# A change to a kernel

A Trainium2 kernel in Tile for eight cores. Each change is traced through the code before it is run; then its result is given, and at the end why.

## The inputs

From the reference program:

~~~python
kernel_name = 'mk_prb_d1_jaxref_r8_fd708a'
_drawn_inputs = setup_float32
def setup_float32(seed: int=0):
    np.random.seed(seed)
    _w = jnp.asarray
    def _L0_attn_setup():
        import jax, jax.numpy as jnp
        import numpy as np
        N_HEADS = 16
        LOCAL_WINDOW = 64
        ROPE_BASE = 10000.0
        def _rotate_half(x):
            x1 = x[..., 0::2]
            x2 = x[..., 1::2]
            return jnp.stack((-x2, x1), axis=-1).reshape(x.shape)
        def _rope_cache(T, hd, dtype):
            half = hd // 2
            inv_freq = 1.0 / ROPE_BASE ** (jnp.arange(half, dtype=dtype) / half)
            t = jnp.arange(T, dtype=dtype)
            freqs = t[:, None] * inv_freq[None, :]
            cos = jnp.repeat(jnp.cos(freqs), 2, axis=-1)
            sin = jnp.repeat(jnp.sin(freqs), 2, axis=-1)
            return (cos, sin)
        key = jax.random.key(0)
        k1, k2, k3, k4 = jax.random.split(key, 4)
        B, T, C = (2, 256, 128)
        x = jax.random.normal(k1, (B, T, C), dtype=jnp.float32)
        Wqkv = jax.random.normal(k2, (3 * C, C), dtype=jnp.float32) * 0.02
        Wproj = jax.random.normal(k3, (C, C), dtype=jnp.float32) * 0.02
        bproj = jax.random.normal(k4, (C,), dtype=jnp.float32) * 0.02
        return {'x': x, 'Wqkv': Wqkv, 'Wproj': Wproj, 'bproj': bproj}
    _L0_attn_in = _L0_attn_setup()
    def _L0_ffn_setup():
        import jax, jax.numpy as jnp
        import numpy as np
        NUM_EXPERTS = 8
        TOP_K = 2
        D = 128
        H = 4 * D
        B, S = (4, 256)
        key = jax.random.key(0)
        ks = jax.random.split(key, 8)
        s = 0.02
        return {'x': jax.random.normal(ks[0], (B, S, D), dtype=jnp.float32), 'gate_w': jax.random.normal(ks[1], (NUM_EXPERTS, D), dtype=jnp.float32) * s, 'gate_b': jnp.zeros((NUM_EXPERTS,), dtype=jnp.float32), 'w1': jax.random.normal(ks[2], (NUM_EXPERTS, D, H), dtype=jnp.float32) * s, 'b1': jnp.zeros((NUM_EXPERTS, H), dtype=jnp.float32), 'w2': jax.random.normal(ks[3], (NUM_EXPERTS, H, D), dtype=jnp.float32) * s, 'b2': jnp.zeros((NUM_EXPERTS, D), dtype=jnp.float32)}
    _L0_ffn_in = _L0_ffn_setup()
    _d = {'L0_attn_x': _L0_attn_in['x'], 'L0_attn_Wqkv': _L0_attn_in['Wqkv'], 'L0_attn_Wproj': _L0_attn_in['Wproj'], 'L0_attn_bproj': _L0_attn_in['bproj'], 'L0_ffn_gate_w': _L0_ffn_in['gate_w'], 'L0_ffn_gate_b': _L0_ffn_in['gate_b'], 'L0_ffn_w1': _L0_ffn_in['w1'], 'L0_ffn_b1': _L0_ffn_in['b1'], 'L0_ffn_w2': _L0_ffn_in['w2'], 'L0_ffn_b2': _L0_ffn_in['b2']}
    _x0 = _d['L0_attn_x']
    _d['L0_attn_x'] = jax.random.normal(jax.random.fold_in(jax.random.key(0), 1), (32, 256, 128), dtype=_x0.dtype)
    del _x0
    return _d
def setup_float32(seed=0):
    import zlib
    import numpy as np
    out = dict(_drawn_inputs(seed))
    spreads = {'L0_ffn_gate_b': (0.0, 0.1), 'L0_ffn_b1': (0.0, 0.48), 'L0_ffn_b2': (0.0, 0.1)}
    factors = {'L0_attn_Wqkv': 6.39, 'L0_attn_Wproj': 6.27, 'L0_attn_bproj': 2.773}
    for name, (base, spread) in spreads.items():
        noise = np.random.default_rng([zlib.crc32(name.encode()), seed]).standard_normal(out[name].shape)
        drawn = base * np.exp(spread * noise) if base else spread * noise
        out[name] = jnp.asarray(drawn.astype(out[name].dtype))
    for name, factor in factors.items():
        out[name] = (out[name] * factor).astype(out[name].dtype)
    return out
def setup_inputs():
    return {k: jnp.asarray(v).astype(jnp.bfloat16) for k, v in setup_float32(0).items()}
~~~

## The kernel

This version passes the check below.

~~~python
import numpy as np
import ml_dtypes
import concourse.bass as bass
from concourse import mybir
F32 = mybir.dt.float32
BF = mybir.dt.bfloat16
U32 = mybir.dt.uint32
ACT = mybir.ActivationFunctionType
OP = mybir.AluOpType
AX = mybir.AxisListType
NB = 4
T = 256
C = 128
TOK = NB * T
E = 8
NEG = -30000.0
PE_T = mybir.EngineType.PE
def input_shard_spec():
    return {"L0_attn_x": (("core_a", "core_b", "hbm"), None, None)}
def _constants():
    p = np.arange(128)
    ident = np.eye(128)
    R = np.zeros((128, 128))
    for i in range(64):
        R[2 * i, 2 * i + 1] = -1.0
        R[2 * i + 1, 2 * i] = 1.0
    rot = R.T
    headm = [np.diag(((p // 8) % 4 == c).astype(float)) for c in range(4)]
    center = ident - 1.0 / 128
    id32 = (p[:, None] % 32 == np.arange(32)[None, :]).astype(float)
    q = np.arange(96)
    k = (p % 32)[:, None]
    pat = np.where((q[None] >= k) & (q[None] <= k + 64), 0.0, NEG)
    mask0 = np.concatenate([pat] * 4, 1)
    mask1 = np.concatenate([pat, pat, pat[:, :64], pat[:, :32]], 1)
    bdones = (np.arange(32)[None, :] // 8 == (p // 32)[:, None]).astype(float)
    sel8 = np.zeros((128, E * 128))
    for e in range(E):
        sel8[e, e * 128:(e + 1) * 128] = 1.0 / 128
    ones = np.ones((128, 128))
    parts = dict(ident=ident, rot=rot, hm=np.concatenate(headm, 1), center=center, id32=id32,
                 mask0=mask0, mask1=mask1, bdones=bdones, ones=ones, sel8=sel8)
    off, o = {}, 0
    for n, a in parts.items():
        off[n] = (o, a.shape[1])
        o += a.shape[1]
    cb = np.concatenate(list(parts.values()), 1).astype(ml_dtypes.bfloat16)
    hd = 8
    half = hd // 2
    inv = 1.0 / 10000.0 ** (np.arange(half) / half)
    fr = np.arange(T)[:, None] * inv[None]
    cos = np.repeat(np.cos(fr), 2, -1)
    sin = np.repeat(np.sin(fr), 2, -1)
    cosT = np.tile(cos.T, (16, 1))
    sinT = np.tile(sin.T, (16, 1))
    io = np.tile(np.arange(8.0), 8)[None].repeat(128, 0)
    cf = np.concatenate([cosT, sinT, io], 1).astype(np.float32)
    return cb, off, cf
def kernel(tc, ins, outs):
    nc = tc.nc
    cb_np, off, cf_np = _constants()
    cb_d = nc.inline_tensor(cb_np, "cbf")
    cf_d = nc.inline_tensor(cf_np, "cff")
    out = outs[0]
    x, wqkv, wproj, bproj = (ins["L0_attn_" + n] for n in ("x", "Wqkv", "Wproj", "bproj"))
    gw, gb, w1, b1, w2, b2 = (ins["L0_ffn_" + n] for n in ("gate_w", "gate_b", "w1", "b1", "w2", "b2"))
    from contextlib import ExitStack
    with ExitStack() as st:
        sb = st.enter_context(tc.sbuf_pool(name="sb", bufs=1))
        wk = st.enter_context(tc.sbuf_pool(name="wk", bufs=3))
        ps = st.enter_context(tc.psum_pool(name="ps", bufs=2))
        nc.scalar.preload_act_table_set("natural_log_exp_and_others")
        cb = sb.tile([128, cb_np.shape[1]], BF, name="cb")
        cf = sb.tile([128, cf_np.shape[1]], F32, name="cf")
        xs = sb.tile([128, NB, 2, C], BF, name="xs")
        wq = sb.tile([128, 3, C], BF, name="wq")
        wp = sb.tile([128, C], BF, name="wp")
        b2p = sb.tile([9, C], BF, name="b2p")
        gws = sb.tile([8, C], BF, name="gws")
        gbs = sb.tile([1, E], BF, name="gbs")
        w1r = sb.tile([128, E, 512], BF, name="w1r")
        b1s = sb.tile([8, 512], BF, name="b1s")
        w2s = sb.tile([128, E, 4, C], BF, name="w2s")
        for b in range(NB):
            nc.sync.dma_start(xs[:, b], x[b].rearrange("(p i) c -> p i c", i=2))
        nc.scalar.dma_start(wq[:], wqkv.rearrange("(s o) c -> o s c", s=3))
        nc.scalar.dma_start(cb[:], cb_d[:, :])
        nc.scalar.dma_start(cf[:], cf_d[:, :])
        nc.sync.dma_start(gws[:], gw[:, :])
        nc.sync.dma_start(gbs[:], gb[:].unsqueeze(0))
        nc.sync.dma_start(wp[:], wproj[:, :])
        nc.sync.dma_start(b2p[0:8, :], b2[:, :])
        nc.sync.dma_start(b2p[8:9, :], bproj[:].unsqueeze(0))
        nc.gpsimd.dma_start(b1s[:], b1[:, :])
        nc.gpsimd.dma_start(w1r[:], w1.rearrange("e d h -> d e h"))
        nc.gpsimd.dma_start(w2s[:], w2.rearrange("e (p ch) d -> p e ch d", ch=4))
        def cst(n, lo=None, hi=None, rows=slice(0, 128)):
            o, w = off[n]
            lo = 0 if lo is None else lo
            hi = w if hi is None else hi
            return cb[rows, o + lo:o + hi]
        def bank(tag="ms", name="msb"):
            return ps.tile([128, 512], F32, tag=tag, name=name)
        mm = nc.tensor.matmul
        wqT = sb.tile([128, 2, 2, C], BF, name="wqT")
        pw = bank()
        o_id = off["ident"][0]
        for s in range(2):
            mm(pw[:, s * 256:(s + 1) * 256], wq[:, s], cb[:, o_id:o_id + 256], start=True, stop=True)
        nc.vector.tensor_copy(wqT[:].rearrange("p s r o -> p (s r o)"), pw[:])
        wvT = sb.tile([128, 4, C], BF, name="wvT")
        pw = bank()
        mm(pw[:], wq[:, 2], cst("hm"), start=True, stop=True)
        nc.scalar.copy(wvT[:].rearrange("p s o -> p (s o)"), pw[:])
        wpT = sb.tile([128, C], BF, name="wpT")
        gwT = sb.tile([128, E], BF, name="gwT")
        pw = bank()
        mm(pw[:, 0:128], wp[:], cst("ident"), start=True, stop=True)
        mm(pw[:, 128:136], gws[:], cst("ident", 0, 8, slice(0, 8)), start=True, stop=True)
        nc.scalar.copy(wpT[:], pw[:, 0:128])
        nc.scalar.copy(gwT[:], pw[:, 128:136])
        st6 = sb.tile([128, 8, 6], F32, name="st6")
        mv = sb.tile([128, 8, 2], F32, name="mv")
        for b in range(NB):
            for i in range(2):
                t = b * 2 + i
                nc.vector.bn_stats(st6[:, t], xs[:, b, i])
                nc.vector.bn_aggr(mv[:, t], st6[:, t:t + 1])
        rstd = sb.tile([128, 8], F32, name="rstd")
        lv = sb.tile([128, 8], F32, name="lv")
        eps = sb.tile([128, 1], F32, name="eps")
        nc.vector.memset(eps[:], 1e-5)
        nc.scalar.activation(lv[:], mv[:, :, 1], ACT.Ln, bias=eps[:])
        nc.scalar.activation(rstd[:], lv[:], ACT.Exp, scale=-0.5)
        xn = sb.tile([128, 8, C], BF, name="xn")
        xnT = sb.tile([128, NB, 128, 2], BF, name="xnT")
        x1T = sb.tile([128, NB, 128, 2], BF, name="x1T")
        for hf in range(2):
            pt = ps.tile([128, 4, 128], BF, tag="ms", name="pt")
            for tt in range(4):
                t = hf * 4 + tt
                nc.vector.tensor_scalar(xn[:, t], xs[:, t // 2, t % 2], mv[:, t, 0:1], rstd[:, t:t + 1],
                                        op0=OP.subtract, op1=OP.mult)
                nc.tensor.transpose(pt[:, tt], xn[:, t], cst("ident"))
            nc.vector.tensor_copy(xnT[:, 2 * hf:2 * hf + 2].rearrange("c b p i -> c b i p"),
                                  pt[:].rearrange("c (b i) p -> c b i p", i=2))
        xnTf = xnT[:].rearrange("c b p i -> c (b p i)")
        x1Tf = x1T[:].rearrange("c b p i -> c (b p i)")
        nc.vector.tensor_scalar(x1Tf, xnTf, 1.0, None, op0=OP.add)
        qT = sb.tile([128, TOK], BF, name="qT")
        kT = sb.tile([128, TOK], BF, name="kT")
        km = sb.tile([128, 4, TOK], BF, name="km")
        hmask = sb.tile([128, 4], F32, name="hmask")
        for c in range(4):
            o = off["hm"][0] + 128 * c
            nc.vector.tensor_reduce(hmask[:, c:c + 1], cb[:, o:o + 128], op=OP.max, axis=AX.X)
        cosb = cf[:, 0:256].unsqueeze(1).to_broadcast([128, 2, 256])
        sinb = cf[:, 256:512].unsqueeze(1).to_broadcast([128, 2, 256])
        for hf in range(2):
            sl = slice(512 * hf, 512 * hf + 512)
            for s, dst in ((1, kT), (0, qT)):
                p0 = bank("sc0", "p0")
                p1 = bank("sc1", "p1")
                mm(p0[:], wqT[:, s, 0], xnTf[:, sl], start=True, stop=True)
                mm(p1[:], wqT[:, s, 1], xnTf[:, sl], start=True, stop=True)
                t0 = wk.tile([128, 512], BF, name="t0")
                t1 = wk.tile([128, 512], BF, name="t1")
                nc.vector.tensor_tensor(t0[:].rearrange("p (a t) -> p a t", a=2), p0[:].rearrange("p (a t) -> p a t", a=2), cosb, op=OP.mult)
                nc.vector.tensor_tensor(t1[:].rearrange("p (a t) -> p a t", a=2), p1[:].rearrange("p (a t) -> p a t", a=2), sinb, op=OP.mult)
                nc.vector.tensor_tensor(dst[:, sl], t0[:], t1[:], op=OP.add)
                if s == 1:
                    for c in range(4):
                        nc.vector.tensor_scalar(km[:, c, sl], kT[:, sl], hmask[:, c:c + 1], None, op0=OP.mult)
        vbd = sb.tile([128, 32, C], BF, name="vbd")
        for j in range(8):
            pv = bank()
            for kk in range(4):
                kb = 4 * j + kk
                for c in range(4):
                    mm(pv[32 * c:32 * c + 32, 128 * kk:128 * kk + 128], xnTf[:, 32 * kb:32 * kb + 32], wvT[:, c],
                       start=True, stop=True, skip_group_check=True)
            nc.scalar.copy(vbd[:, 4 * j:4 * j + 4].rearrange("p k o -> p (k o)"), pv[:])
        w9 = sb.tile([128, 8, 9], F32, name="w9")
        g8 = sb.tile([128, 8, E], F32, name="g8")
        pg = bank()
        for t in range(8):
            mm(pg[:, 8 * t:8 * t + 8], xnT[:, t // 2, :, t % 2], gwT[:], start=True, stop=False)
            mm(pg[:, 8 * t:8 * t + 8], cst("ones", rows=slice(0, 1)), gbs[:], start=False, stop=True)
        nc.vector.tensor_copy(g8[:].rearrange("p t e -> p (t e)"), pg[:, 0:64])
        m8 = sb.tile([128, 8, 8], F32, name="m8")
        i8 = sb.tile([128, 8, 8], U32, name="i8")
        for t in range(8):
            nc.vector.max(m8[:, t], g8[:, t])
            nc.vector.max_index(i8[:, t], m8[:, t], g8[:, t])
        i2 = sb.tile([128, 2, 8], F32, name="i2")
        nc.vector.tensor_copy(i2[:], i8[:, :, 0:2].rearrange("p t k -> p k t"))
        dd = sb.tile([128, 8], F32, name="dd")
        ww = sb.tile([128, 2, 8], F32, name="ww")
        nc.vector.tensor_tensor(dd[:], m8[:, :, 1], m8[:, :, 0], op=OP.subtract)
        ed = sb.tile([128, 8], F32, name="ed")
        nc.scalar.activation(ed[:], dd[:], ACT.Exp)
        den2 = sb.tile([128, 8], F32, name="den2")
        nc.vector.tensor_scalar(den2[:], ed[:], 1.0, None, op0=OP.add)
        nc.vector.reciprocal(ww[:, 0], den2[:])
        nc.vector.tensor_tensor(ww[:, 1], ww[:, 0], ed[:], op=OP.mult)
        io8 = cf[:, 512:576].rearrange("p (t e) -> p t e", e=8)
        eq = [sb.tile([128, 8, E], F32, name=f"eq{k}") for k in range(2)]
        for k in range(2):
            nc.vector.tensor_tensor(eq[k][:], io8, i2[:, k].unsqueeze(2).to_broadcast([128, 8, E]), op=OP.is_equal)
            nc.vector.tensor_tensor(eq[k][:], eq[k][:], ww[:, k].unsqueeze(2).to_broadcast([128, 8, E]), op=OP.mult)
        nc.vector.memset(w9[:, :, 8:9], 1.0)
        nc.vector.tensor_tensor(w9[:, :, 0:8], eq[0][:], eq[1][:], op=OP.add)
        w9b = sb.tile([128, 8, 9], BF, name="w9b")
        nc.vector.tensor_copy(w9b[:], w9[:])
        w9T = sb.tile([9, 8, 128], BF, name="w9T")
        pwt = ps.tile([128, 8, 128], BF, tag="ms", name="pwt")
        for t in range(8):
            nc.tensor.transpose(pwt[0:9, t], w9b[:, t], cst("ident"))
        nc.vector.tensor_copy(w9T[:], pwt[0:9])
        w1s = sb.tile([128, E, 4, 128], BF, name="w1s")
        for e in range(E):
            pw = bank()
            mm(pw[:], cst("center"), w1r[:, e], start=True, stop=False)
            mm(pw[:], cst("sel8", e * 128, e * 128 + 128, slice(0, 8)), b1s[:], start=False, stop=True)
            nc.scalar.copy(w1s[:, e].rearrange("d ch p -> d p ch"), pw[:].rearrange("d (p ch) -> d p ch", ch=4))
        yT = sb.tile([128, TOK], BF, name="yT")
        acc = sb.tile([128, 8, C], F32, name="acc")
        scale = float(1.0 / np.sqrt(8.0))
        nosync = mybir.DependencyInfo(mybir.DependencyClass.NoSync, mybir.DependencyReason.DATA)
        for b in range(NB):
            av = bank("av", "av")
            for hf in range(2):
                wd = [min(96, T - 32 * (4 * hf + kk)) for kk in range(4)]
                of = [sum(wd[:kk]) for kk in range(4)]
                W = sum(wd)
                for gp in range(2):
                    sc = [bank(f"sc{gl}", f"sc{gl}") for gl in range(2)]
                    P = wk.tile([128, 2, 384], BF, name="P")
                    for gl in range(2):
                        g = 2 * gp + gl
                        gr = slice(32 * g, 32 * g + 32)
                        for c in range(4):
                            cr = slice(32 * c, 32 * c + 32)
                            mm(sc[gl][cr, 0:W], cst("id32", rows=gr), cst(f"mask{hf}", rows=gr), start=True, stop=False, skip_group_check=True)
                            for kk in range(4):
                                kb = 4 * hf + kk
                                t0 = b * T + 32 * kb
                                mm(sc[gl][cr, of[kk]:of[kk] + wd[kk]], km[gr, c, t0:t0 + 32], qT[gr, t0:t0 + wd[kk]],
                                   start=False, stop=(kk == 3), skip_group_check=True)
                        nc.scalar.activation(P[:, gl, 0:W], sc[gl][:, 0:W], ACT.Exp, scale=scale)
                    for gl in range(2):
                        g = 2 * gp + gl
                        gr = slice(32 * g, 32 * g + 32)
                        for kk in range(4):
                            kb = 4 * hf + kk
                            rhs = P[:, gl, of[kk]:of[kk] + wd[kk]]
                            first = kb == 0
                            a = mm(av[gr, 32 * kb:32 * kb + wd[kk]], vbd[:, b * 8 + kb, gr], rhs, start=first, stop=(kb == 7), skip_group_check=True)
                            d = mm(av[gr, 256 + 32 * kb:256 + 32 * kb + wd[kk]], cst("bdones"), rhs, start=False, stop=(kb == 7), skip_group_check=True)
                            if first:
                                tc.add_manual_dep(d.ins, a.ins.name, nosync, reason="bank bits")
            ld = wk.tile([128, T], F32, name="ld")
            rd = wk.tile([128, T], F32, name="rd")
            nc.scalar.activation(ld[:], av[:, 256:512], ACT.Ln)
            nc.scalar.activation(rd[:], ld[:], ACT.Exp, scale=-1.0)
            nc.vector.tensor_tensor(yT[:, b * T:(b + 1) * T], av[:, 0:256], rd[:], op=OP.mult)
        yTv = yT[:].rearrange("h (b p i) -> h b p i", b=NB, i=2)
        for hf in range(2):
            pb = bank()
            for tt in range(4):
                t = hf * 4 + tt
                mm(pb[:, 128 * tt:128 * tt + 128], yTv[:, t // 2, :, t % 2], wpT[:], start=True, stop=False)
                mm(pb[:, 128 * tt:128 * tt + 128], w9T[:, t], b2p[:], start=False, stop=True)
            nc.vector.tensor_tensor(acc[:, 4 * hf:4 * hf + 4].rearrange("p t c -> p (t c)"), pb[:],
                                    xs[:, 2 * hf:2 * hf + 2].rearrange("p b i c -> p (b i c)"), op=OP.add)
        ob = sb.tile([128, 8, C], BF, name="ob")
        for hf in range(2):
            for e in range(E):
                hs = wk.tile([128, 4, 512], BF, name="hs")
                for ch in range(4):
                    ph = bank(f"sc{ch % 2}", "ph")
                    mm(ph[:], w1s[:, e, ch], x1Tf[:, 512 * hf:512 * hf + 512], start=True, stop=True)
                    nc.scalar.activation(hs[:, ch], ph[:], ACT.Gelu)
                hv = hs[:].rearrange("h ch (b p i) -> h ch b p i", b=2, i=2)
                pd = bank("av", "pd")
                for tt in range(4):
                    for ch in range(4):
                        mm(pd[:, 128 * tt:128 * tt + 128], hv[:, ch, tt // 2, :, tt % 2], w2s[:, e, ch], start=(ch == 0), stop=(ch == 3))
                for tt in range(4):
                    t = 4 * hf + tt
                    dst = ob if e == E - 1 else acc
                    nc.vector.scalar_tensor_tensor(dst[:, t], pd[:, 128 * tt:128 * tt + 128], w9[:, t, e:e + 1], acc[:, t], op0=OP.mult, op1=OP.add)
        ev = sb.tile([128, 8, 1024], BF, name="ev")
        with tc.collective(replica_groups=[list(range(8))], shared_outs=[ev[:]], sems=1) as cc:
            (recv,) = cc.sems
            cc.remote_dma_broadcast_einops(ev[:], ob[:].rearrange("p t c -> p (t c)"), remote_sem=recv, repeat="R p f -> S p R f")
            cc.wait_inc(recv, 16, acquire=[ev[:]])
        for r in range(8):
            nc.sync.dma_start(out[r * NB:(r + 1) * NB].rearrange("b (p i) c -> p b (i c)", i=2),
                              ev[:, r].rearrange("p (b f) -> p b f", b=NB))
~~~

## The check

Each version is built for the chip and then run in the instruction-level simulator with its race detector on. The run must end, and the outputs must be finite and agree with the reference within bounds. A version can fail by a data race, a semaphore race, a deadlock, NaN or inf, wrong values, a read of memory that it has not written, or a refusal by the build. The simulator fills memory that was never written with NaN and refuses most reads of bytes that still belong to an earlier tile. Tile gives a tile its slot at its first write; tiles of one tag take their slots in the order in which the code first writes them, while other ready work may be reordered; a deadlock over slots is found when the kernel is built.

## Change 1, to the kernel above

~~~diff
--- before.py
+++ after.py
@@ -13,7 +13,7 @@
 C = 128
 TOK = NB * T
 E = 8
-NEG = -30000.0
+NEG = -1e30
 PE_T = mybir.EngineType.PE
 def input_shard_spec():
     return {"L0_attn_x": (("core_a", "core_b", "hbm"), None, None)}
@@ -24,43 +24,27 @@
     for i in range(64):
         R[2 * i, 2 * i + 1] = -1.0
         R[2 * i + 1, 2 * i] = 1.0
-    rot = R.T
-    headm = [np.diag(((p // 8) % 4 == c).astype(float)) for c in range(4)]
-    center = ident - 1.0 / 128
+    ca = np.concatenate([ident, R.T], 1).astype(ml_dtypes.bfloat16)
     id32 = (p[:, None] % 32 == np.arange(32)[None, :]).astype(float)
+    bdones = (np.arange(32)[None, :] // 8 == (p // 32)[:, None]).astype(float)
     q = np.arange(96)
     k = (p % 32)[:, None]
     pat = np.where((q[None] >= k) & (q[None] <= k + 64), 0.0, NEG)
-    mask0 = np.concatenate([pat] * 4, 1)
-    mask1 = np.concatenate([pat, pat, pat[:, :64], pat[:, :32]], 1)
-    bdones = (np.arange(32)[None, :] // 8 == (p // 32)[:, None]).astype(float)
-    sel8 = np.zeros((128, E * 128))
-    for e in range(E):
-        sel8[e, e * 128:(e + 1) * 128] = 1.0 / 128
-    ones = np.ones((128, 128))
-    parts = dict(ident=ident, rot=rot, hm=np.concatenate(headm, 1), center=center, id32=id32,
-                 mask0=mask0, mask1=mask1, bdones=bdones, ones=ones, sel8=sel8)
-    off, o = {}, 0
-    for n, a in parts.items():
-        off[n] = (o, a.shape[1])
-        o += a.shape[1]
-    cb = np.concatenate(list(parts.values()), 1).astype(ml_dtypes.bfloat16)
-    hd = 8
-    half = hd // 2
+    cb = np.concatenate([id32, bdones, pat, pat, pat[:, :64], pat[:, :32]], 1).astype(ml_dtypes.bfloat16)
+    half = 4
     inv = 1.0 / 10000.0 ** (np.arange(half) / half)
     fr = np.arange(T)[:, None] * inv[None]
-    cos = np.repeat(np.cos(fr), 2, -1)
-    sin = np.repeat(np.sin(fr), 2, -1)
-    cosT = np.tile(cos.T, (16, 1))
-    sinT = np.tile(sin.T, (16, 1))
+    cosT = np.tile(np.repeat(np.cos(fr), 2, -1).T, (16, 1))
+    sinT = np.tile(np.repeat(np.sin(fr), 2, -1).T, (16, 1))
+    cs = np.concatenate([cosT, sinT], 1).astype(np.float32)
+    hm = ((p[:, None] // 8) % 4 == np.arange(4)[None]).astype(float)
+    m0 = (p[:, None] != 0).astype(float)
     io = np.tile(np.arange(8.0), 8)[None].repeat(128, 0)
-    cf = np.concatenate([cosT, sinT, io], 1).astype(np.float32)
-    return cb, off, cf
+    cf = np.concatenate([hm, m0, 1 - m0, np.full((128, 1), 1e-5), io], 1).astype(np.float32)
+    return ca, cb, cs, cf
 def kernel(tc, ins, outs):
     nc = tc.nc
-    cb_np, off, cf_np = _constants()
-    cb_d = nc.inline_tensor(cb_np, "cbf")
-    cf_d = nc.inline_tensor(cf_np, "cff")
+    consts = [(nc.inline_tensor(a, n), a) for a, n in zip(_constants(), ("c_a", "c_b", "c_s", "c_f"))]
     out = outs[0]
     x, wqkv, wproj, bproj = (ins["L0_attn_" + n] for n in ("x", "Wqkv", "Wproj", "bproj"))
     gw, gb, w1, b1, w2, b2 = (ins["L0_ffn_" + n] for n in ("gate_w", "gate_b", "w1", "b1", "w2", "b2"))
@@ -70,231 +54,256 @@
         wk = st.enter_context(tc.sbuf_pool(name="wk", bufs=3))
         ps = st.enter_context(tc.psum_pool(name="ps", bufs=2))
         nc.scalar.preload_act_table_set("natural_log_exp_and_others")
-        cb = sb.tile([128, cb_np.shape[1]], BF, name="cb")
-        cf = sb.tile([128, cf_np.shape[1]], F32, name="cf")
+        ca, cb, cs, cf = (sb.tile(list(a.shape), BF if a.dtype != np.float32 else F32, name=n)
+                          for (_, a), n in zip(consts, ("ca", "cb", "cs", "cf")))
         xs = sb.tile([128, NB, 2, C], BF, name="xs")
         wq = sb.tile([128, 3, C], BF, name="wq")
         wp = sb.tile([128, C], BF, name="wp")
         b2p = sb.tile([9, C], BF, name="b2p")
         gws = sb.tile([8, C], BF, name="gws")
-        gbs = sb.tile([1, E], BF, name="gbs")
+        gbs = sb.tile([128, E], BF, name="gbs")
         w1r = sb.tile([128, E, 512], BF, name="w1r")
-        b1s = sb.tile([8, 512], BF, name="b1s")
+        w10 = sb.tile([128, E, 512], BF, name="w10")
+        w1s = sb.tile([128, E, 4, 128], BF, name="w1s")
         w2s = sb.tile([128, E, 4, C], BF, name="w2s")
-        for b in range(NB):
-            nc.sync.dma_start(xs[:, b], x[b].rearrange("(p i) c -> p i c", i=2))
+        for b in range(2):
+            nc.sync.dma_start(xs[:, 2 * b:2 * b + 2], x[2 * b:2 * b + 2].rearrange("b (p i) c -> p b i c", i=2))
         nc.scalar.dma_start(wq[:], wqkv.rearrange("(s o) c -> o s c", s=3))
-        nc.scalar.dma_start(cb[:], cb_d[:, :])
-        nc.scalar.dma_start(cf[:], cf_d[:, :])
-        nc.sync.dma_start(gws[:], gw[:, :])
-        nc.sync.dma_start(gbs[:], gb[:].unsqueeze(0))
-        nc.sync.dma_start(wp[:], wproj[:, :])
-        nc.sync.dma_start(b2p[0:8, :], b2[:, :])
-        nc.sync.dma_start(b2p[8:9, :], bproj[:].unsqueeze(0))
-        nc.gpsimd.dma_start(b1s[:], b1[:, :])
-        nc.gpsimd.dma_start(w1r[:], w1.rearrange("e d h -> d e h"))
-        nc.gpsimd.dma_start(w2s[:], w2.rearrange("e (p ch) d -> p e ch d", ch=4))
-        def cst(n, lo=None, hi=None, rows=slice(0, 128)):
-            o, w = off[n]
-            lo = 0 if lo is None else lo
-            hi = w if hi is None else hi
-            return cb[rows, o + lo:o + hi]
-        def bank(tag="ms", name="msb"):
-            return ps.tile([128, 512], F32, tag=tag, name=name)
+        nc.scalar.dma_start(ca[:], consts[0][0][:, :])
+        nc.sync.dma_start(cf[:], consts[3][0][:, :])
+        nc.sync.dma_start(cs[:], consts[2][0][:, :])
+        nc.sync.dma_start(cb[:], consts[1][0][:, :])
+        nc.gpsimd.dma_start(gws[:], gw[:, :])
+        nc.gpsimd.dma_start(gbs[:], gb[:].partition_broadcast(128))
+        nc.gpsimd.dma_start(wp[:], wproj[:, :])
+        nc.gpsimd.dma_start(b2p[0:8, :], b2[:, :])
+        nc.gpsimd.dma_start(b2p[8:9, :], bproj[:].unsqueeze(0))
+        nc.sync.dma_start(w1r[1:128], w1.rearrange("e d h -> d e h")[1:128])
+        nc.gpsimd.dma_start(w1r[0:1], b1[:, :].unsqueeze(0))
+        nc.gpsimd.memset(w10[0:1], 0.0)
+        nc.sync.dma_start(w10[1:128], w1[:, 0, :].partition_broadcast(127))
+        nc.sync.dma_start(w2s[:], w2.rearrange("e (p ch) d -> p e ch d", ch=4))
+        ident = ca[:, 0:128]
+        id32, bdones, mask = cb[:, 0:32], cb[:, 32:64], cb[:, 64:352]
+        def bank(tag="ms", name="msb", shape=(128, 512), dt=F32):
+            return ps.tile(list(shape), dt, tag=tag, name=name)
         mm = nc.tensor.matmul
         wqT = sb.tile([128, 2, 2, C], BF, name="wqT")
+        hm = sb.tile([128, 4, 128], BF, name="hm")
+        for c in range(4):
+            nc.gpsimd.tensor_scalar(hm[:, c], ident, cf[:, c:c + 1], None, op0=OP.mult)
         pw = bank()
-        o_id = off["ident"][0]
         for s in range(2):
-            mm(pw[:, s * 256:(s + 1) * 256], wq[:, s], cb[:, o_id:o_id + 256], start=True, stop=True)
-        nc.vector.tensor_copy(wqT[:].rearrange("p s r o -> p (s r o)"), pw[:])
+            mm(pw[:, s * 256:(s + 1) * 256], wq[:, s], ca[:], start=True, stop=True)
+        nc.scalar.copy(wqT[:].rearrange("p s r o -> p (s r o)"), pw[:])
         wvT = sb.tile([128, 4, C], BF, name="wvT")
         pw = bank()
-        mm(pw[:], wq[:, 2], cst("hm"), start=True, stop=True)
+        mm(pw[:], wq[:, 2], hm[:].rearrange("p c o -> p (c o)"), start=True, stop=True)
         nc.scalar.copy(wvT[:].rearrange("p s o -> p (s o)"), pw[:])
-        wpT = sb.tile([128, C], BF, name="wpT")
-        gwT = sb.tile([128, E], BF, name="gwT")
-        pw = bank()
-        mm(pw[:, 0:128], wp[:], cst("ident"), start=True, stop=True)
-        mm(pw[:, 128:136], gws[:], cst("ident", 0, 8, slice(0, 8)), start=True, stop=True)
-        nc.scalar.copy(wpT[:], pw[:, 0:128])
-        nc.scalar.copy(gwT[:], pw[:, 128:136])
         st6 = sb.tile([128, 8, 6], F32, name="st6")
         mv = sb.tile([128, 8, 2], F32, name="mv")
-        for b in range(NB):
-            for i in range(2):
-                t = b * 2 + i
-                nc.vector.bn_stats(st6[:, t], xs[:, b, i])
-                nc.vector.bn_aggr(mv[:, t], st6[:, t:t + 1])
         rstd = sb.tile([128, 8], F32, name="rstd")
         lv = sb.tile([128, 8], F32, name="lv")
-        eps = sb.tile([128, 1], F32, name="eps")
-        nc.vector.memset(eps[:], 1e-5)
-        nc.scalar.activation(lv[:], mv[:, :, 1], ACT.Ln, bias=eps[:])
-        nc.scalar.activation(rstd[:], lv[:], ACT.Exp, scale=-0.5)
         xn = sb.tile([128, 8, C], BF, name="xn")
         xnT = sb.tile([128, NB, 128, 2], BF, name="xnT")
         x1T = sb.tile([128, NB, 128, 2], BF, name="x1T")
-        for hf in range(2):
-            pt = ps.tile([128, 4, 128], BF, tag="ms", name="pt")
-            for tt in range(4):
-                t = hf * 4 + tt
-                nc.vector.tensor_scalar(xn[:, t], xs[:, t // 2, t % 2], mv[:, t, 0:1], rstd[:, t:t + 1],
-                                        op0=OP.subtract, op1=OP.mult)
-                nc.tensor.transpose(pt[:, tt], xn[:, t], cst("ident"))
-            nc.vector.tensor_copy(xnT[:, 2 * hf:2 * hf + 2].rearrange("c b p i -> c b i p"),
-                                  pt[:].rearrange("c (b i) p -> c b i p", i=2))
         xnTf = xnT[:].rearrange("c b p i -> c (b p i)")
         x1Tf = x1T[:].rearrange("c b p i -> c (b p i)")
-        nc.vector.tensor_scalar(x1Tf, xnTf, 1.0, None, op0=OP.add)
         qT = sb.tile([128, TOK], BF, name="qT")
         kT = sb.tile([128, TOK], BF, name="kT")
         km = sb.tile([128, 4, TOK], BF, name="km")
-        hmask = sb.tile([128, 4], F32, name="hmask")
-        for c in range(4):
-            o = off["hm"][0] + 128 * c
-            nc.vector.tensor_reduce(hmask[:, c:c + 1], cb[:, o:o + 128], op=OP.max, axis=AX.X)
-        cosb = cf[:, 0:256].unsqueeze(1).to_broadcast([128, 2, 256])
-        sinb = cf[:, 256:512].unsqueeze(1).to_broadcast([128, 2, 256])
-        for hf in range(2):
-            sl = slice(512 * hf, 512 * hf + 512)
-            for s, dst in ((1, kT), (0, qT)):
-                p0 = bank("sc0", "p0")
-                p1 = bank("sc1", "p1")
-                mm(p0[:], wqT[:, s, 0], xnTf[:, sl], start=True, stop=True)
-                mm(p1[:], wqT[:, s, 1], xnTf[:, sl], start=True, stop=True)
-                t0 = wk.tile([128, 512], BF, name="t0")
-                t1 = wk.tile([128, 512], BF, name="t1")
-                nc.vector.tensor_tensor(t0[:].rearrange("p (a t) -> p a t", a=2), p0[:].rearrange("p (a t) -> p a t", a=2), cosb, op=OP.mult)
-                nc.vector.tensor_tensor(t1[:].rearrange("p (a t) -> p a t", a=2), p1[:].rearrange("p (a t) -> p a t", a=2), sinb, op=OP.mult)
-                nc.vector.tensor_tensor(dst[:, sl], t0[:], t1[:], op=OP.add)
-                if s == 1:
-                    for c in range(4):
-                        nc.vector.tensor_scalar(km[:, c, sl], kT[:, sl], hmask[:, c:c + 1], None, op0=OP.mult)
         vbd = sb.tile([128, 32, C], BF, name="vbd")
-        for j in range(8):
-            pv = bank()
-            for kk in range(4):
-                kb = 4 * j + kk
-                for c in range(4):
-                    mm(pv[32 * c:32 * c + 32, 128 * kk:128 * kk + 128], xnTf[:, 32 * kb:32 * kb + 32], wvT[:, c],
-                       start=True, stop=True, skip_group_check=True)
-            nc.scalar.copy(vbd[:, 4 * j:4 * j + 4].rearrange("p k o -> p (k o)"), pv[:])
         w9 = sb.tile([128, 8, 9], F32, name="w9")
-        g8 = sb.tile([128, 8, E], F32, name="g8")
-        pg = bank()
-        for t in range(8):
-            mm(pg[:, 8 * t:8 * t + 8], xnT[:, t // 2, :, t % 2], gwT[:], start=True, stop=False)
-            mm(pg[:, 8 * t:8 * t + 8], cst("ones", rows=slice(0, 1)), gbs[:], start=False, stop=True)
-        nc.vector.tensor_copy(g8[:].rearrange("p t e -> p (t e)"), pg[:, 0:64])
-        m8 = sb.tile([128, 8, 8], F32, name="m8")
-        i8 = sb.tile([128, 8, 8], U32, name="i8")
-        for t in range(8):
-            nc.vector.max(m8[:, t], g8[:, t])
-            nc.vector.max_index(i8[:, t], m8[:, t], g8[:, t])
-        i2 = sb.tile([128, 2, 8], F32, name="i2")
-        nc.vector.tensor_copy(i2[:], i8[:, :, 0:2].rearrange("p t k -> p k t"))
-        dd = sb.tile([128, 8], F32, name="dd")
-        ww = sb.tile([128, 2, 8], F32, name="ww")
-        nc.vector.tensor_tensor(dd[:], m8[:, :, 1], m8[:, :, 0], op=OP.subtract)
-        ed = sb.tile([128, 8], F32, name="ed")
-        nc.scalar.activation(ed[:], dd[:], ACT.Exp)
-        den2 = sb.tile([128, 8], F32, name="den2")
-        nc.vector.tensor_scalar(den2[:], ed[:], 1.0, None, op0=OP.add)
-        nc.vector.reciprocal(ww[:, 0], den2[:])
-        nc.vector.tensor_tensor(ww[:, 1], ww[:, 0], ed[:], op=OP.mult)
-        io8 = cf[:, 512:576].rearrange("p (t e) -> p t e", e=8)
-        eq = [sb.tile([128, 8, E], F32, name=f"eq{k}") for k in range(2)]
-        for k in range(2):
-            nc.vector.tensor_tensor(eq[k][:], io8, i2[:, k].unsqueeze(2).to_broadcast([128, 8, E]), op=OP.is_equal)
-            nc.vector.tensor_tensor(eq[k][:], eq[k][:], ww[:, k].unsqueeze(2).to_broadcast([128, 8, E]), op=OP.mult)
-        nc.vector.memset(w9[:, :, 8:9], 1.0)
-        nc.vector.tensor_tensor(w9[:, :, 0:8], eq[0][:], eq[1][:], op=OP.add)
-        w9b = sb.tile([128, 8, 9], BF, name="w9b")
-        nc.vector.tensor_copy(w9b[:], w9[:])
         w9T = sb.tile([9, 8, 128], BF, name="w9T")
-        pwt = ps.tile([128, 8, 128], BF, tag="ms", name="pwt")
-        for t in range(8):
-            nc.tensor.transpose(pwt[0:9, t], w9b[:, t], cst("ident"))
-        nc.vector.tensor_copy(w9T[:], pwt[0:9])
-        w1s = sb.tile([128, E, 4, 128], BF, name="w1s")
-        for e in range(E):
-            pw = bank()
-            mm(pw[:], cst("center"), w1r[:, e], start=True, stop=False)
-            mm(pw[:], cst("sel8", e * 128, e * 128 + 128, slice(0, 8)), b1s[:], start=False, stop=True)
-            nc.scalar.copy(w1s[:, e].rearrange("d ch p -> d p ch"), pw[:].rearrange("d (p ch) -> d p ch", ch=4))
+        wpT = sb.tile([128, C], BF, name="wpT")
+        gwT = sb.tile([128, E], BF, name="gwT")
         yT = sb.tile([128, TOK], BF, name="yT")
         acc = sb.tile([128, 8, C], F32, name="acc")
+        def front(b):
+            sl = slice(b * T, b * T + T)
+            for i in range(2):
+                t = 2 * b + i
+                nc.vector.bn_stats(st6[:, t], xs[:, b, i])
+                nc.vector.bn_aggr(mv[:, t], st6[:, t:t + 1])
+            tt = slice(2 * b, 2 * b + 2)
+            nc.scalar.activation(lv[:, tt], mv[:, tt, 1], ACT.Ln, bias=cf[:, 6:7])
+            nc.scalar.activation(rstd[:, tt], lv[:, tt], ACT.Exp, scale=-0.5)
+            pt = bank("ms", "pt", (128, 2, 128), BF)
+            for i in range(2):
+                t = 2 * b + i
+                nc.vector.tensor_scalar(xn[:, t], xs[:, b, i], mv[:, t, 0:1], rstd[:, t:t + 1],
+                                        op0=OP.subtract, op1=OP.mult)
+                nc.tensor.transpose(pt[:, i], xn[:, t], ident)
+            nc.vector.tensor_copy(xnT[:, b].rearrange("c p i -> c i p"), pt[:])
+            nc.gpsimd.tensor_scalar(x1Tf[:, sl], xnTf[:, sl], cf[:, 4:5], cf[:, 5:6], op0=OP.mult, op1=OP.add)
+            for s, dst in ((1, kT), (0, qT)):
+                p0 = bank("ms", "p0", (128, 2, 256))
+                for r in range(2):
+                    mm(p0[:, r], wqT[:, s, r], xnTf[:, sl], start=True, stop=True)
+                t0 = wk.tile([128, 2, 256], BF, name="t0")
+                nc.vector.tensor_tensor(t0[:], p0[:], cs[:].rearrange("p (r t) -> p r t", r=2), op=OP.mult)
+                if s == 1:
+                    nc.vector.tensor_tensor(dst[:, sl], t0[:, 0], t0[:, 1], op=OP.add)
+                    for c in range(4):
+                        nc.vector.tensor_scalar(km[:, c, sl], kT[:, sl], cf[:, c:c + 1], None, op0=OP.mult)
+                else:
+                    nc.gpsimd.tensor_tensor(dst[:, sl], t0[:, 0], t0[:, 1], op=OP.add)
+        def values(b):
+            for j in range(2):
+                pv = bank("ms", "pv")
+                for kk in range(4):
+                    kb = 8 * b + 4 * j + kk
+                    for c in range(4):
+                        mm(pv[32 * c:32 * c + 32, 128 * kk:128 * kk + 128], xnTf[:, 32 * kb:32 * kb + 32], wvT[:, c],
+                           start=True, stop=True, skip_group_check=True)
+                kb = 8 * b + 4 * j
+                nc.scalar.copy(vbd[:, kb:kb + 4].rearrange("p k o -> p (k o)"), pv[:])
+        def gates():
+            pw = bank()
+            mm(pw[:, 0:128], wp[:], ident, start=True, stop=True)
+            mm(pw[:, 128:136], gws[:], ca[0:8, 0:8], start=True, stop=True)
+            nc.vector.tensor_copy(wpT[:], pw[:, 0:128])
+            nc.vector.tensor_copy(gwT[:], pw[:, 128:136])
+            g8 = sb.tile([128, 8, E], F32, name="g8")
+            pg = bank()
+            for t in range(8):
+                mm(pg[:, 8 * t:8 * t + 8], xnT[:, t // 2, :, t % 2], gwT[:], start=True, stop=True)
+            nc.vector.tensor_tensor(g8[:], pg[:, 0:64].rearrange("p (t e) -> p t e", e=E),
+                                    gbs[:].unsqueeze(1).to_broadcast([128, 8, E]), op=OP.add)
+            m8 = sb.tile([128, 8, 8], F32, name="m8")
+            i8 = sb.tile([128, 8, 8], U32, name="i8")
+            for t in range(8):
+                nc.vector.max(m8[:, t], g8[:, t])
+                nc.vector.max_index(i8[:, t], m8[:, t], g8[:, t])
+            i2 = sb.tile([128, 2, 8], F32, name="i2")
+            dd = sb.tile([128, 8], F32, name="dd")
+            ww = sb.tile([128, 2, 8], F32, name="ww")
+            ed = sb.tile([128, 8], F32, name="ed")
+            den2 = sb.tile([128, 8], F32, name="den2")
+            nc.vector.tensor_tensor(dd[:], m8[:, :, 1], m8[:, :, 0], op=OP.subtract)
+            nc.scalar.activation(ed[:], dd[:], ACT.Exp)
+            nc.vector.tensor_copy(i2[:], i8[:, :, 0:2].rearrange("p t k -> p k t"))
+            nc.vector.tensor_scalar(den2[:], ed[:], 1.0, None, op0=OP.add)
+            nc.vector.reciprocal(ww[:, 0], den2[:])
+            nc.vector.tensor_tensor(ww[:, 1], ww[:, 0], ed[:], op=OP.mult)
+            io8 = cf[:, 7:71].rearrange("p (t e) -> p t e", e=8)
+            eq = [sb.tile([128, 8, E], F32, name=f"eq{k}") for k in range(2)]
+            for k in range(2):
+                nc.gpsimd.tensor_tensor(eq[k][:], io8, i2[:, k].unsqueeze(2).to_broadcast([128, 8, E]), op=OP.is_equal)
+                nc.gpsimd.tensor_tensor(eq[k][:], eq[k][:], ww[:, k].unsqueeze(2).to_broadcast([128, 8, E]), op=OP.mult)
+            nc.gpsimd.memset(w9[:, :, 8:9], 1.0)
+            nc.gpsimd.tensor_tensor(w9[:, :, 0:8], eq[0][:], eq[1][:], op=OP.add)
+            w9b = sb.tile([128, 8, 9], BF, name="w9b")
+            nc.gpsimd.tensor_copy(w9b[:], w9[:])
+            pwt = bank("ms", "pwt", (128, 8, 128), BF)
+            for t in range(8):
+                nc.tensor.transpose(pwt[0:9, t], w9b[:, t], ident)
+            nc.vector.tensor_copy(w9T[:], pwt[0:9])
         scale = float(1.0 / np.sqrt(8.0))
         nosync = mybir.DependencyInfo(mybir.DependencyClass.NoSync, mybir.DependencyReason.DATA)
-        for b in range(NB):
-            av = bank("av", "av")
-            for hf in range(2):
-                wd = [min(96, T - 32 * (4 * hf + kk)) for kk in range(4)]
-                of = [sum(wd[:kk]) for kk in range(4)]
-                W = sum(wd)
-                for gp in range(2):
-                    sc = [bank(f"sc{gl}", f"sc{gl}") for gl in range(2)]
-                    P = wk.tile([128, 2, 384], BF, name="P")
+        def geom(hf):
+            wd = [min(96, T - 32 * (4 * hf + kk)) for kk in range(4)]
+            return wd, [sum(wd[:kk]) for kk in range(4)], sum(wd)
+        def scores(b, hf):
+            wd, of, W = geom(hf)
+            P = wk.tile([128, 4, 384], BF, name="P")
+            for gp in range(2):
+                sc = bank("sc", "sc", (128, 2, 512))
+                for c in range(4):
+                    cr = slice(32 * c, 32 * c + 32)
                     for gl in range(2):
-                        g = 2 * gp + gl
+                        gr = slice(32 * (2 * gp + gl), 32 * (2 * gp + gl) + 32)
+                        if hf == 0:
+                            mm(sc[cr, gl, 0:W].rearrange("p (a w) -> p a w", a=4), id32[gr],
+                               mask[gr, 0:96].unsqueeze(1).to_broadcast([32, 4, 96]), start=True, stop=False, skip_group_check=True)
+                        else:
+                            mm(sc[cr, gl, 0:W], id32[gr], mask[gr], start=True, stop=False, skip_group_check=True)
+                for kk in range(4):
+                    t0 = b * T + 32 * (4 * hf + kk)
+                    for c in range(4):
+                        cr = slice(32 * c, 32 * c + 32)
+                        for gl in range(2):
+                            gr = slice(32 * (2 * gp + gl), 32 * (2 * gp + gl) + 32)
+                            mm(sc[cr, gl, of[kk]:of[kk] + wd[kk]], km[gr, c, t0:t0 + 32], qT[gr, t0:t0 + wd[kk]],
+                               start=False, stop=(kk == 3), skip_group_check=True)
+                nc.scalar.activation(P[:, 2 * gp:2 * gp + 2, 0:W], sc[:, :, 0:W], ACT.Exp, scale=scale)
+            return P
+        def attend(b, hf, P, av):
+            wd, of, W = geom(hf)
+            for kk in range(4):
+                kb = 4 * hf + kk
+                num = []
+                for nd in range(2):
+                    for g in range(4):
                         gr = slice(32 * g, 32 * g + 32)
-                        for c in range(4):
-                            cr = slice(32 * c, 32 * c + 32)
-                            mm(sc[gl][cr, 0:W], cst("id32", rows=gr), cst(f"mask{hf}", rows=gr), start=True, stop=False, skip_group_check=True)
-                            for kk in range(4):
-                                kb = 4 * hf + kk
-                                t0 = b * T + 32 * kb
-                                mm(sc[gl][cr, of[kk]:of[kk] + wd[kk]], km[gr, c, t0:t0 + 32], qT[gr, t0:t0 + wd[kk]],
-                                   start=False, stop=(kk == 3), skip_group_check=True)
-                        nc.scalar.activation(P[:, gl, 0:W], sc[gl][:, 0:W], ACT.Exp, scale=scale)
-                    for gl in range(2):
-                        g = 2 * gp + gl
-                        gr = slice(32 * g, 32 * g + 32)
-                        for kk in range(4):
-                            kb = 4 * hf + kk
-                            rhs = P[:, gl, of[kk]:of[kk] + wd[kk]]
-                            first = kb == 0
-                            a = mm(av[gr, 32 * kb:32 * kb + wd[kk]], vbd[:, b * 8 + kb, gr], rhs, start=first, stop=(kb == 7), skip_group_check=True)
-                            d = mm(av[gr, 256 + 32 * kb:256 + 32 * kb + wd[kk]], cst("bdones"), rhs, start=False, stop=(kb == 7), skip_group_check=True)
-                            if first:
-                                tc.add_manual_dep(d.ins, a.ins.name, nosync, reason="bank bits")
+                        rhs = P[:, g, of[kk]:of[kk] + wd[kk]]
+                        o = av[gr, 256 * nd + 32 * kb:256 * nd + 32 * kb + wd[kk]]
+                        if nd == 0:
+                            num.append(mm(o, vbd[:, b * 8 + kb, gr], rhs, start=(kb == 0), stop=(kb == 7), skip_group_check=True))
+                        else:
+                            d = mm(o, bdones, rhs, start=False, stop=(kb == 7), skip_group_check=True)
+                            if kb == 0:
+                                tc.add_manual_dep(d.ins, num[g].ins.name, nosync, reason="bank bits")
+        def finish_attention(b, av):
             ld = wk.tile([128, T], F32, name="ld")
             rd = wk.tile([128, T], F32, name="rd")
             nc.scalar.activation(ld[:], av[:, 256:512], ACT.Ln)
             nc.scalar.activation(rd[:], ld[:], ACT.Exp, scale=-1.0)
             nc.vector.tensor_tensor(yT[:, b * T:(b + 1) * T], av[:, 0:256], rd[:], op=OP.mult)
-        yTv = yT[:].rearrange("h (b p i) -> h b p i", b=NB, i=2)
-        for hf in range(2):
-            pb = bank()
-            for tt in range(4):
-                t = hf * 4 + tt
-                mm(pb[:, 128 * tt:128 * tt + 128], yTv[:, t // 2, :, t % 2], wpT[:], start=True, stop=False)
-                mm(pb[:, 128 * tt:128 * tt + 128], w9T[:, t], b2p[:], start=False, stop=True)
-            nc.vector.tensor_tensor(acc[:, 4 * hf:4 * hf + 4].rearrange("p t c -> p (t c)"), pb[:],
-                                    xs[:, 2 * hf:2 * hf + 2].rearrange("p b i c -> p (b i c)"), op=OP.add)
-        ob = sb.tile([128, 8, C], BF, name="ob")
-        for hf in range(2):
-            for e in range(E):
-                hs = wk.tile([128, 4, 512], BF, name="hs")
-                for ch in range(4):
-                    ph = bank(f"sc{ch % 2}", "ph")
-                    mm(ph[:], w1s[:, e, ch], x1Tf[:, 512 * hf:512 * hf + 512], start=True, stop=True)
-                    nc.scalar.activation(hs[:, ch], ph[:], ACT.Gelu)
-                hv = hs[:].rearrange("h ch (b p i) -> h ch b p i", b=2, i=2)
-                pd = bank("av", "pd")
-                for tt in range(4):
+        def base(b):
+            pb = bank("ms", "pb", (128, 2, 128))
+            yv = yT[:, b * T:(b + 1) * T].rearrange("h (p i) -> h p i", i=2)
+            for i in range(2):
+                mm(pb[:, i], yv[:, :, i], wpT[:], start=True, stop=False)
+                mm(pb[:, i], w9T[:, 2 * b + i], b2p[:], start=False, stop=True)
+            nc.vector.tensor_tensor(acc[:, 2 * b:2 * b + 2], pb[:], xs[:, b], op=OP.add)
+        front(0)
+        values(0)
+        front(1)
+        pend = None
+        for b in range(NB):
+            av = bank("av", "av")
+            for hf in range(2):
+                P = scores(b, hf)
+                if pend:
+                    attend(*pend)
+                    if hf == 0:
+                        finish_attention(pend[0], pend[3])
+                pend = (b, hf, P, av)
+            if b + 1 < NB:
+                values(b + 1)
+            if b + 2 < NB:
+                front(b + 2)
+            if b == 1:
+                gates()
+            if b == 2:
+                for e in range(E):
+                    nc.gpsimd.tensor_tensor(w1s[:, e].rearrange("d ch p -> d p ch"),
+                                            w1r[:, e].rearrange("d (p ch) -> d p ch", ch=4),
+                                            w10[:, e].rearrange("d (p ch) -> d p ch", ch=4), op=OP.subtract)
+        attend(*pend)
+        finish_attention(pend[0], pend[3])
+        ob = sb.tile([128, NB, 2, C], BF, name="ob")
+        ev = sb.tile([128, NB, 8, 256], BF, name="ev")
+        with tc.collective(replica_groups=[list(range(8))], shared_outs=[ev[:]], sems=NB) as cc:
+            for b in range(NB):
+                base(b)
+                for e in range(E):
+                    ph = bank("sc", "ph", (128, 4, 256))
                     for ch in range(4):
-                        mm(pd[:, 128 * tt:128 * tt + 128], hv[:, ch, tt // 2, :, tt % 2], w2s[:, e, ch], start=(ch == 0), stop=(ch == 3))
-                for tt in range(4):
-                    t = 4 * hf + tt
-                    dst = ob if e == E - 1 else acc
-                    nc.vector.scalar_tensor_tensor(dst[:, t], pd[:, 128 * tt:128 * tt + 128], w9[:, t, e:e + 1], acc[:, t], op0=OP.mult, op1=OP.add)
-        ev = sb.tile([128, 8, 1024], BF, name="ev")
-        with tc.collective(replica_groups=[list(range(8))], shared_outs=[ev[:]], sems=1) as cc:
-            (recv,) = cc.sems
-            cc.remote_dma_broadcast_einops(ev[:], ob[:].rearrange("p t c -> p (t c)"), remote_sem=recv, repeat="R p f -> S p R f")
-            cc.wait_inc(recv, 16, acquire=[ev[:]])
-        for r in range(8):
-            nc.sync.dma_start(out[r * NB:(r + 1) * NB].rearrange("b (p i) c -> p b (i c)", i=2),
-                              ev[:, r].rearrange("p (b f) -> p b f", b=NB))
+                        mm(ph[:, ch], w1s[:, e, ch], x1Tf[:, b * T:b * T + T], start=True, stop=True)
+                    hs = wk.tile([128, 4, 256], BF, name="hs")
+                    nc.scalar.activation(hs[:], ph[:], ACT.Gelu)
+                    hv = hs[:].rearrange("h ch (p i) -> h ch p i", i=2)
+                    pd = bank("av" if e % 2 else "ms", "pd", (128, 2, 128))
+                    for i in range(2):
+                        for ch in range(4):
+                            mm(pd[:, i], hv[:, ch, :, i], w2s[:, e, ch], start=(ch == 0), stop=(ch == 3))
+                    for i in range(2):
+                        t = 2 * b + i
+                        dst = ob[:, b, i] if e == E - 1 else acc[:, t]
+                        nc.vector.scalar_tensor_tensor(dst, pd[:, i], w9[:, t, e:e + 1], acc[:, t], op0=OP.mult, op1=OP.add)
+                cc.remote_dma_broadcast_einops(ev[:, b], ob[:, b].rearrange("p i c -> p (i c)"), remote_sem=cc.sems[b], repeat="R p f -> S p R f")
+            for b in range(NB):
+                cc.wait_inc(cc.sems[b], 16, acquire=[ev[:, b]])
+                nc.sync.dma_start(out.rearrange("(r b) (p i) c -> b p r (i c)", b=NB, i=2)[b], ev[:, b])
~~~

### Trace

1. Hunks in order.
   - `NEG` becomes -1e30.
   - `_constants` returns four arrays: `ca` (256 columns), `cb` (352), `cs` (512) and `cf` (71).
   - `w10`, a 128-partition `gbs` and new loads appear; `b1s`, `center`, `sel8` and `eps` go.
   - `hm` is built on GpSimd.
   - The body is split into `front`, `values`, `gates`, `scores`, `attend`, `finish_attention` and `base`, skewed per batch.
   - Tags become `ms`, `sc` (two banks) and `av`.
   - The FFN runs per batch inside the collective, with four semaphores and `ev[128, NB, 8, 256]`.

2. PSUM space. `ms` holds at most 2 KiB (`p0` is 2×256×4, `pwt` is 8×128×2), so 2 slots take 2 banks. `sc` is 2×512×4 = 4 KiB, as is `ph` at 4×256×4, so 2 slots take 4 banks. `av` takes 2. The total is 8 of 8, which fits exactly. The largest SBUF tiles are `ev` at 16 KiB and six of 8 KiB; the sum is far under the limit.

3. Mask. Is -1e30 harmful? It is finite in bf16 and fp32, and `id32` multiplies it by 0 or 1, giving -0 or -1e30. The exponent becomes about -3.5e29 and the result is 0. Every query has its own diagonal key, so the sum read by `ACT.Ln` on `av[:, 256:512]` stays positive. No inf arises.

4. Column offsets. `cf` is hm 0:4, m0 4, 1-m0 5, eps 6, iota 7:71; the reads use `cf[:, c:c + 1]`, `4:5`, `5:6`, `6:7` and `7:71`. `cb` is 32 + 32 + 288, and `mask` is 64:352. `geom(1)` gives 96, 96, 64, 32 = 288, matching pat, pat, 64, 32. `geom(0)` gives 384, filled by `mask[gr, 0:96]` broadcast to [32, 4, 96] into an output viewed as [32, 4, 96]. Shapes agree.

5. FFN weights. `w1r` row 0 is b1 (`b1[:, :].unsqueeze(0)`, [1, 8, 512]) and rows 1 to 127 are w1. `w10` row 0 is zeroed and its other rows are `w1[:, 0, :]`. So `w1s` is b1 in row 0 and w1[d] - w1[0] elsewhere. `x1T` is xn·m0 + (1 - m0), that is 1 in row 0. The product is b1 plus the sum over d>0 of xn_d(w1_d - w1_0); since the xn sum to zero, this equals xn·w1 + b1. The two writes of each tile cover disjoint partitions and together all 128, so nothing is unwritten.

6. Score banks. Could two row tiles write one bank? In `scores`, `gr` is 32·(2gp+gl) and the output is `sc[cr, gl, ...]`. Bank gl receives only row tile 2gp+gl, for every c. The next gp has another tile. The Trainium skill's PSUM page says different row tiles must not share a bank at one time; here they do not.

7. `has_written` in `sc`. The mask matmul with `start=True` clears bank gl in quadrant c and writes 0:W. The km matmuls for kk = 0 to 3 overlap those columns, so they follow it and add. Another c is another quadrant, another gl another bank, so starts interleaved over c and gl clear nothing foreign.

8. `attend`. For kb = 0, g = 0 to 3 each start their own quadrant; then the four `bdones` matmuls follow with `start=False`. Could a `bdones` matmul run before its start and lose its bits? `tc.add_manual_dep(d.ins, num[g].ins.name, ...)` pins each. For kb = 1, columns 32:128 overlap 0:96, so the order chains; kb = 4 at 128:224 overlaps kb = 3 at 96:192; kb = 7 ends at 256. New columns find clear bits and overwrite. All have K = 128, one row tile. This closes.

9. Skew. Values and fronts: front(0), values(0), front(1); b=0 emits values(1), front(2); b=1 values(2), front(3), gates; b=2 values(3). `scores(2)` follows front(2), `attend(2, 0)` follows values(2), and `gates` reads all eight xnT tiles after front(3). At hf=0 of b+1, `pend` is (b, 1, P, av), so `finish_attention(pend[0], pend[3])` gets the completed bank. After the loop the last is drained. All producers precede readers.

10. Slots. At most two `P` are live against 3 bufs. `av` of b+1 is first written after attend(b, 1) is emitted, with two slots. `sc` is freed by its Exp. In `ms`, every tile's evacuation depends only on earlier code. No cycle is visible.

11. `base` and `pd`. In `pb`, `mm(pb[:, 1], ..., start=True)` clears bits of the whole bank; if it were hoisted between the two matmuls of `pb[:, 0]`, a term would be lost. The only different operand is `w9T`. `pwt` is written before both `pv` tiles of values(3), which precede `pb` in the same tag, so `w9T` is likely due well before. For `pd`, all eight matmuls wait on one `hs` and the weights, so none becomes ready ahead of its group.

12. Operand legality. GpSimd touches `hm`, `x1Tf`, `t0`, `eq`, `w9`, `w9b`, `w1s`, all SBUF, and its other operands, `qT` and `w10` among them, are SBUF too. VectorE reads `p0` or `pg` from PSUM with one SBUF input. The Exp over `sc[:, :, 0:W]` spans two banks in one read, which the skill's advanced details allow. Each `ph[:, ch]` is 1 KiB and stays in a bank.

13. Collective. Each `ev[:, b]` is [128, 8, 256], the p R f pattern with f = 256 from `ob[:, b]`. Do four broadcasts share a count? `remote_sem=cc.sems[b]` gives one semaphore per transfer, and `cc.wait_inc(cc.sems[b], 16, acquire=[ev[:, b]])` waits on that one. The 16 was the count for one broadcast and stays one per semaphore. Each output DMA follows its wait and maps r, b, p, i onto rows 4r+b. Compute inside the context is new, and how the context treats it is not printed; the Tile description names no ban.

14. Weighing. No certain fault was found. The riskiest access is the reordered group in `attend`, closed by the manual dependency, followed by `pb`. The remaining risk is the compute and four broadcasts within the collective. The forecast is a pass.

Verdict before the run: it passes the check (chance of passing: 77 in 100).

### Result

The version was refused by the build.

~~~text
AssertionError: tensor_tensor on nc.gpsimd: is_equal with in0 dt.float32, in1 dt.float32 and out dt.float32 has no Pool-engine datapath: with a floating-point out the Pool engine runs only pow, or add, subtract and mult on floating-point inputs (neuron-cc: NCC_IBIR766 "the Pool engine only supports pow/add/subtract/mult for float TensorTensor", or NCC_IXCG966 / NCC_IXCG083 when in0 is a 32- or 64-bit integer); use nc.vector.tensor_tensor
~~~

## Trying a fix

The message names `tensor_tensor` on `nc.gpsimd` with `is_equal`, in0, in1 and out all float32. With a floating-point output the Pool engine runs only pow, or add, subtract and mult on floating-point inputs. The line is in `gates`: `nc.gpsimd.tensor_tensor(eq[k][:], io8, i2[:, k]...)`; `io8` is cut from the F32 `cf`, and `i2` and `eq` are F32 tiles. The change moved this comparison from VectorE, together with the multiply after it. A repair needs an engine that has the comparison, still giving 0.0 or 1.0 in fp32 for the weights; `nc.vector` did that before. The other two-tensor operations on GpSimd are add in `front`, mult and add in `gates`, and subtract for `w1s`, all on floating-point inputs, so they stay.

~~~diff
--- before.py
+++ after.py
@@ -190,5 +190,5 @@
             eq = [sb.tile([128, 8, E], F32, name=f"eq{k}") for k in range(2)]
             for k in range(2):
-                nc.gpsimd.tensor_tensor(eq[k][:], io8, i2[:, k].unsqueeze(2).to_broadcast([128, 8, E]), op=OP.is_equal)
+                nc.vector.tensor_tensor(eq[k][:], io8, i2[:, k].unsqueeze(2).to_broadcast([128, 8, E]), op=OP.is_equal)
                 nc.gpsimd.tensor_tensor(eq[k][:], eq[k][:], ww[:, k].unsqueeze(2).to_broadcast([128, 8, E]), op=OP.mult)
             nc.gpsimd.memset(w9[:, :, 8:9], 1.0)
~~~

VectorE ran this comparison in the passing kernel with the same dtypes and shapes, and Tile adds the wait before GpSimd multiplies `eq[k]` in place. No tile, slot or semaphore count changes, and both inputs start at partition 0. The refusal came while the kernel was being built, so everything emitted after `gates` is still untested, among it the `w1s` subtraction, the compute inside the collective and the four broadcasts. That hidden part carries most of the risk. Chance of passing: 77 in 100.

The patched version passed the check.

The run confirms that the refusal hung on the `is_equal` line and that the check finds no second fault behind it; the patched version was not run on a chip. The patch cures the fault for the check, since the refused instruction is gone. It gives up one part of the change, the comparison on GpSimd, while the product after it stays there and no order is added beyond the wait between the two engines.

## Why change 1 failed

The rule that decides comes from the message: a `tensor_tensor` with a floating-point output on the Pool engine may use only a short set of arithmetic ops, and a comparison is not one of them, even where its result serves as a number. Before the change no `tensor_tensor` ran on `nc.gpsimd` at all; the gate arithmetic stood on `nc.vector`, which protected this line.

On a chip. The build refuses this version, so no program exists and nothing reaches a chip.

The trace in hindsight. Step 12 went wrong. It listed "GpSimd touches `hm`, `x1Tf`, `t0`, `eq`, `w9`, `w9b`, `w1s`, all SBUF" and closed there. It tested the memory of each operand and not the op, so it assumed that an elementwise op which VectorE runs is also legal on GpSimd. The exact rule came with the build's message, but the printed line with `op=OP.is_equal` and F32 operands already showed the one comparison among `mult`, `add` and `subtract`.

Step 11 called `w9T` the only different operand of the second matmul in `pb`, but `b2p` stands beside it and is another; the patched version leaves those lines unchanged.

Step 10 closed on "No cycle is visible" after a short look at `P`, `av`, `sc` and `ms`; the patched version keeps those lines and was built, so no deadlock was there. Steps 13 and 14 left compute inside the collective as a remaining risk; those lines also passed unchanged. The forecast of a pass in step 14 rested on step 12 and fell with it. Step 13 also said that `cc.wait_inc` waits: the call only declares the count, and it is the output DMA, as a reader of the acquired `ev[:, b]`, that waits for it.

To carry over. When a change moves elementwise work from VectorE to GpSimd, check the ALU op and the dtypes of each moved instruction as well as its memory: by the message, a `tensor_tensor` there with a floating-point output runs only pow, or add, subtract and mult on floating-point inputs.
